# A change to a kernel

A Trainium2 kernel in raw Bass. Each change is traced through the code before it is run; then its result is given, and at the end why.

## The inputs

From the reference program:

~~~python
kernel_name = 'mk_cond_seq_d1_seqx_r4_af4df1'
~~~

The reference program's inputs, by name, type and shape:

~~~text
x: float32 [16, 256, 256]
cond_1024: float32 [16, 256]
L0_cond_ln_g: float32 [256]
L0_cond_ln_b: float32 [256]
L0_cond_Wg: float32 [256, 256]
L0_cond_bg: float32 [256]
L0_cond_Wb: float32 [256, 256]
L0_cond_bb: float32 [256]
L0_cond_Wqkv: float32 [768, 256]
L0_cond_bqkv: float32 [768]
L0_cond_Wp: float32 [256, 256]
L0_cond_bp: float32 [256]
L0_cond_W1: float32 [1024, 256]
L0_cond_b1: float32 [1024]
L0_cond_W2: float32 [256, 1024]
L0_cond_b2: float32 [256]
~~~

## The kernel

This version passes the check below.

~~~python
from contextlib import ExitStack
import concourse.bass as bass
from concourse import mybir
F32 = mybir.dt.float32
F32R = mybir.dt.float32r
F16 = mybir.dt.float16
BF16 = mybir.dt.bfloat16
ALU = mybir.AluOpType
ACT = mybir.ActivationFunctionType
AX = mybir.AxisListType
P = 128
B, N, D, H = 16, 256, 256, 16
HD = D // H
KT = D // P
TT = N // P
HH = H // 2
EPS = 1e-5
ROWS = 4 * HD + 2
VC = 2 * HD
LAG = 3
LEAD = 1
PR = 8
S_MT1, S_Q, S_K, S_MT0, S_AT, S_V, S_P, S_XT = 1, 2, 3, 7, 8, 8, 10, 13
WARM = 14
NSTK = 9
S_O1, S_O0 = 3, 11
def cond_block(nc, x, condT, vectors, WgT, WbT, WqkvT, WpT, bp, out):
    gb_dram = nc.dram_tensor("gb_rows", (B, 2 * D), F32, kind="Internal").ap()
    with ExitStack() as ctx:
        def sb(name, shape, dt=F32):
            return ctx.enter_context(nc.sbuf_tensor(name, shape, dt))
        def pb(name):
            return ctx.enter_context(nc.psum_tensor(name, [P, 512], F32))
        def sem(name):
            return ctx.enter_context(nc.semaphore(name))
        wqkv = sb("wqkv", [P, KT, 3 * D])
        wqkv_h = sb("wqkv_h", [P, KT, 3 * D], F32R)
        wqkv_l = sb("wqkv_l", [P, KT, 3 * D], F32R)
        wp = sb("wp", [P, KT, D])
        wp_h = sb("wp_h", [P, KT, D], F32R)
        wp_l = sb("wp_l", [P, KT, D], F32R)
        wg = sb("wg", [P, KT, D])
        wb = sb("wb", [P, KT, D])
        cond = sb("cond", [P, KT, B])
        vrows = sb("vrows", [7 * KT, P])
        vecs = sb("vecs", [P, 7, KT])
        row = sb("row", [1, 3 * D])
        row_l = sb("row_l", [1, 3 * D], F32R)
        rows = sb("rows", [P, 3 * D], F32R)
        ones_r = sb("ones_r", [P, N], F32R)
        ones = sb("ones", [P, P])
        ident = sb("ident", [P, P])
        zrows = sb("zrows", [2 * HH, N])
        zeros = sb("zeros", [P, 512], BF16)
        bv16 = sb("bv16", [P, KT])
        gT = sb("gT", [P, KT, B])
        bT = sb("bT", [P, KT, B])
        gfull = sb("gfull", [P, KT, B])
        bfull = sb("bfull", [P, KT, B])
        gbrow = sb("gbrow", [B, 2 * D])
        xa = sb("xa", [P, 2, TT, D])
        stats = sb("stats", [P, TT, 6])
        mv = sb("mv", [P, TT, 2])
        pause = sb("pause", [P, 1])
        vare = sb("vare", [P, 2, TT])
        rstd = sb("rstd", [P, 2, TT])
        minus_half = sb("minus_half", [P, 2, TT])
        xn = sb("xn", [P, TT, D])
        gcol = sb("gcol", [P, KT])
        bcol = sb("bcol", [P, KT])
        hT = sb("hT", [P, KT, N])
        hT_h = sb("hT_h", [P, 2, KT, N], F32R)
        hT_l = sb("hT_l", [P, 2, KT, N], F32R)
        qk_h = sb("qk_h", [P, 2, 2, 2, N], F32R)
        qk_l = sb("qk_l", [P, 2, 2, 2, N], F32R)
        qst = sb("qst", [P, 2, H, N], F32R)
        kst = sb("kst", [P, 2, H, N], F32R)
        v_st = sb("v_st", [P, 2, TT, H, VC])
        mx = sb("mx", [P, 2, 2, P])
        m_h = sb("m_h", [HH * TT, 2, P], F32R)
        m_l = sb("m_l", [HH * TT, 2, P], F32R)
        p32 = sb("p32", [P, PR, KT * N])
        oT = sb("oT", [P, 2, 2 * N])
        rec = sb("rec", [P, 2, TT, HH, 1])
        att = sb("att", [P, TT, D])
        aT_h = sb("aT_h", [P, KT, N], F32R)
        aT_l = sb("aT_l", [P, KT, N], F32R)
        xd = sb("xd", [P, 2, TT, D])
        gb = sb("gb", [P, 2, 2 * D])
        h1 = sb("h1", [P, TT, D])
        stats2 = sb("stats2", [P, TT, 6])
        mv2 = sb("mv2", [P, TT, 2])
        h1b = sb("h1b", [P, TT, D])
        y = sb("y", [P, 2, TT, D])
        st_ps = [pb("st0"), pb("st1")]
        sa_ps = [pb("sa0"), pb("sa1")]
        pv_ps = [pb("pv0"), pb("pv1")]
        m0, m1 = pb("m0"), pb("m1")
        small_in = sem("small_in")
        wqkv_in = sem("wqkv_in")
        wp_in = sem("wp_in")
        x_in = [sem("x_in0"), sem("x_in1")]
        xd_in = [sem("xd_in0"), sem("xd_in1")]
        stack_in = [[sem(f"stack_in{g}{p}") for p in range(2)] for g in range(2)]
        max_in = [[sem(f"max_in{g}{p}") for p in range(2)] for g in range(2)]
        ones_in = sem("ones_in")
        qk_row_in = sem("qk_row_in")
        out_row_in = sem("out_row_in")
        y_out = [sem("y_out0"), sem("y_out1")]
        gb_out = sem("gb_out")
        ident_zero = sem("ident_zero")
        ident_ready = sem("ident_ready")
        zeros_ready = sem("zeros_ready")
        pad_k_zero = sem("pad_k_zero")
        pad_1_zero = sem("pad_1_zero")
        rows_zero = sem("rows_zero")
        mx_zero = sem("mx_zero")
        pad_v_zero = sem("pad_v_zero")
        wqkvh_ready = sem("wqkvh_ready")
        wph_ready = sem("wph_ready")
        wqkvl_ready = sem("wqkvl_ready")
        wpl_ready = sem("wpl_ready")
        vecT_done = sem("vecT_done")
        vecs_ready = sem("vecs_ready")
        bv16_ready = sem("bv16_ready")
        gammaT_done = sem("gammaT_done")
        gT_ready = sem("gT_ready")
        gfull_ready = sem("gfull_ready")
        gbrow_done = sem("gbrow_done")
        gbrow_ready = sem("gbrow_ready")
        brow_done = sem("brow_done")
        brow_ready = sem("brow_ready")
        rowh_ready = sem("rowh_ready")
        rowl_ready = sem("rowl_ready")
        consts_ready = sem("consts_ready")
        v_step = sem("v_step")
        rstd_ready = sem("rstd_ready")
        xn_ready = sem("xn_ready")
        xnT_done = sem("xnT_done")
        hT_ready = sem("hT_ready")
        hTh_ready = sem("hTh_ready")
        hTl_ready = sem("hTl_ready")
        gcol_ready = sem("gcol_ready")
        q_done = sem("q_done")
        k_done = sem("k_done")
        qh_ready = sem("qh_ready")
        kh_ready = sem("kh_ready")
        ql_ready = sem("ql_ready")
        kl_ready = sem("kl_ready")
        v_done = sem("v_done")
        v_ready = sem("v_ready")
        sa_done = sem("sa_done")
        max_done = sem("max_done")
        mT_done = sem("mT_done")
        mh_ready = sem("mh_ready")
        ml_ready = sem("ml_ready")
        st_done = sem("st_done")
        exp_done = sem("exp_done")
        pv_done = sem("pv_done")
        oT_ready = sem("oT_ready")
        o_done = sem("o_done")
        rec_ready = sem("rec_ready")
        att_ready = sem("att_ready")
        attT_done = sem("attT_done")
        aTh_ready = sem("aTh_ready")
        aTl_ready = sem("aTl_ready")
        proj_done = sem("proj_done")
        h1_ready = sem("h1_ready")
        ln2_step = sem("ln2_step")
        h1b_ready = sem("h1b_ready")
        y_ready = sem("y_ready")
        def wait(eng, s, value):
            if value > 0:
                eng.wait_ge(s, value)
        def raw(ap):
            return ap.bitcast(F32)
        def has(a):
            return 0 <= a < B
        def first(a):
            return a == 0
        def half(a):
            return a // 2
        def par(a):
            return a % 2
        def steps(body, first=-2, last=B + 1):
            for b in range(first, last):
                body(b)
        x_t = x.rearrange("b (p t) d -> b p t d", p=P)
        out_t = out.rearrange("b (p t) d -> b p t d", p=P)
        block = ctx.enter_context(nc.Block())
        @block.sync
        def _(sp):
            sp.dma_start(xa[:, 0], x_t[0]).then_inc(x_in[0], 16)
            for dst, src in [
                (vrows[:], vectors),
                (cond[:], condT.rearrange("(k p) n -> p k n", p=P)),
                (wg[:], WgT.rearrange("(k p) n -> p k n", p=P)),
                (wb[:], WbT.rearrange("(k p) n -> p k n", p=P)),
                (row[:, 0:2 * D], vectors[4 * KT:6 * KT, :].rearrange("(a r) n -> a (r n)", a=1)),
                (row[:, 2 * D:3 * D], bp.rearrange("(a n) -> a n", a=1)),
            ]:
                sp.dma_start(dst, src).then_inc(small_in, 16)
            sp.dma_start(wqkv[:], WqkvT.rearrange("(k p) n -> p k n", p=P)).then_inc(wqkv_in, 16)
            sp.dma_start(xa[:, 1], x_t[1]).then_inc(x_in[1], 16)
            sp.dma_start(wp[:], WpT.rearrange("(k p) n -> p k n", p=P)).then_inc(wp_in, 16)
            sp.wait_ge(rowl_ready, 1)
            sp.dma_start(raw(rows[1:2, 0:2 * D]), raw(row_l[:, 0:2 * D])).then_inc(qk_row_in, 16)
            sp.wait_ge(consts_ready, 4)
            sp.wait_ge(pad_k_zero, 1)
            sp.wait_ge(pad_1_zero, 2)
            sp.dma_start(raw(kst[4 * HD:ROWS]).rearrange("r p h n -> r (p h n)"), ones[:]).then_inc(ones_in, 16)
            sp.wait_ge(gbrow_ready, 1)
            sp.dma_start(gb_dram, gbrow[:]).then_inc(gb_out, 16)
            sp.wait_ge(rowl_ready, 2)
            sp.dma_start(raw(rows[1:2, 2 * D:3 * D]), raw(row_l[:, 2 * D:3 * D])).then_inc(out_row_in, 16)
            sp.wait_ge(gb_out, 16)
            def stack(a, g, t):
                if not has(a):
                    return
                if first(a):
                    sp.wait_ge(pad_v_zero, 1)
                wait(sp, st_done, 16 * (a - 2) + HH * (g + 1))
                wait(sp, (ql_ready, kl_ready)[t], 1 * a + 1)
                s, p = stack_in[g][par(a)], par(a)
                dst, hi, lo = (qst, kst)[t], qk_h[:, p, t, g, :], qk_l[:, p, t, g, :]
                for r, src in enumerate((hi, lo, hi, lo) if t == 0 else (hi, hi, lo, lo)):
                    sp.dma_start(raw(dst[r * HD:(r + 1) * HD, p, g * HH:(g + 1) * HH, :]),
                                 raw(src)).then_inc(s, 16)
                if t == 0:
                    sp.dma_start(raw(qst[4 * HD:ROWS, p, g * HH:(g + 1) * HH, :]), zrows[:]).then_inc(s, 16)
            def maxima(a, g):
                if not has(a):
                    return
                wait(sp, ml_ready, 2 * a + g + 1)
                p = par(a)
                for r, m in ((0, m_h), (1, m_l)):
                    sp.dma_start(raw(qst[4 * HD + r:4 * HD + r + 1, p, g * HH:(g + 1) * HH, :])
                                 .rearrange("a h (t n) -> a (h t) n", t=TT),
                                 raw(m[:, g, :])).then_inc(max_in[g][p], 16)
            def step(b):
                stack(b + 1, 1, 0)
                stack(b + 1, 1, 1)
                maxima(b, 1)
                if has(b + 4):
                    wait(sp, xn_ready, 1 * (b + 2) + 1)
                    sp.dma_start(xa[:, par(b + 4)], x_t[b + 4]).then_inc(x_in[par(b + 4)], 16)
                stack(b + 2, 0, 0)
                maxima(b + 1, 0)
                stack(b + 2, 0, 1)
                if has(b):
                    wait(sp, y_ready, 1 * (b - 2) + 1)
                    sp.dma_start(xd[:, par(b)], x_t[b]).then_inc(xd_in[par(b)], 16)
                    sp.dma_start(gb[:, par(b)], gb_dram[b].rearrange("(a n) -> a n", a=1)
                                 .broadcast_to([P, 2 * D])).then_inc(xd_in[par(b)], 16)
                if has(b - 2):
                    wait(sp, y_ready, 1 * (b - 2) + 1)
                    sp.dma_start(out_t[b - 2], y[:, par(b - 2)]).then_inc(y_out[par(b - 2)], 16)
            steps(step, last=B + 2)
            for p in range(2):
                sp.wait_ge(y_out[p], 16 * (B // 2))
        @block.gpsimd
        def _(pool):
            pool.memset(ident[:], 0.0).then_inc(ident_zero, 1)
            pool.wait_ge(ident_zero, 1)
            pool.affine_select(out=ident[:], in_=ident[:], compare_op=ALU.not_equal, fill=1.0, base=0,
                               pattern=[[-1, P]], channel_multiplier=1).then_inc(ident_ready, 1)
            def step(b):
                for h in range(H):
                    if h == 4:
                        one, two = has(b + 3), has(b - 2)
                        if one:
                            wait(pool, v_step, 3 * (b + 3) + 3)
                            wait(pool, xn_ready, 1 * (b + 3))
                        if two:
                            wait(pool, ln2_step, 4 * (b - 2) + 3)
                            wait(pool, y_ready, 1 * (b - 2))
                        which = slice(0 if one else 1, 2 if two else 1)
                        pool.tensor_tensor(rstd[:, which], vare[:, which], minus_half[:, which],
                                           ALU.pow).then_inc(rstd_ready, 1)
                    if h == 1 and has(b - 2):
                        wait(pool, h1_ready, 1 * (b - 2) + 1)
                        wait(pool, y_ready, 1 * (b - 3) + 1)
                        pool.tensor_tensor(h1b[:], h1[:],
                                           gb[:, par(b - 2), D:2 * D].rearrange("p (a n) -> p a n", a=1)
                                           .broadcast_to([P, TT, D]), ALU.add).then_inc(h1b_ready, 1)
            pool.memset(raw(kst[:, 0]), 0.0).then_inc(pad_k_zero, 1)
            pool.memset(raw(rows[:]), 0.0).then_inc(rows_zero, 1)
            pool.memset(mx[:].rearrange("p a g c -> p (a g c)"), 0.0).then_inc(mx_zero, 1)
            step(-3)
            steps(step, last=B + 2)
        @block.scalar
        def _(act):
            def high_h(a, k):
                if not has(a):
                    return
                wait(act, xnT_done, 1 * a + 1)
                wait(act, v_done, 1 * (a - 2) + 1)
                nc.scalar.activation(hT_h[:, par(a), k, :], m0[:, k * N:(k + 1) * N], ACT.Identity,
                                     bias=bcol[:, k:k + 1], scale=gcol[:, k:k + 1]).then_inc(hTh_ready, 1)
            def high_max(a, g, ps):
                wait(act, mT_done, 2 * a + g + 1)
                wait(act, max_in[g][1 - par(a)], 32 * half(a - 1) + 32)
                nc.scalar.activation(m_h[:, g, :], ps[0:HH * TT, 0:P], ACT.Copy, scale=-1.0).then_inc(mh_ready, 1)
            def evict_out(a, g):
                if not has(a):
                    return
                wait(act, pv_done, 4 * a + 2 * g + 2)
                wait(act, o_done, 2 * (a - 1) + g + 1)
                nc.scalar.activation(oT[:, g, :], pv_ps[g][:], ACT.Copy).then_inc(oT_ready, 1)
            def step(b):
                for h in range(H):
                    if h == S_O1:
                        evict_out(b - 1, 1)
                    if h == S_O0:
                        evict_out(b, 0)
                    if h == S_Q + 4 and has(b + 2):
                        a = b + 2
                        wait(act, q_done, 1 * a + 1)
                        wait(act, stack_in[1][par(a)], 16 * NSTK * half(a))
                        wait(act, stack_in[0][par(a)], 16 * NSTK * half(a))
                        nc.scalar.activation(qk_h[:, par(a), 0].rearrange("p g n -> p (g n)"), m0[:],
                                             ACT.Copy).then_inc(qh_ready, 1)
                    if h == S_K + 4 and has(b + 2):
                        a = b + 2
                        wait(act, k_done, 1 * a + 1)
                        nc.scalar.activation(qk_h[:, par(a), 1].rearrange("p g n -> p (g n)"), m1[:],
                                             ACT.Copy).then_inc(kh_ready, 1)
                    if h == S_AT + 1 and has(b - 1):
                        wait(act, attT_done, 1 * (b - 1) + 1)
                        wait(act, proj_done, 1 * (b - 2) + 1)
                        nc.scalar.activation(aT_h[:].rearrange("p k n -> p (k n)"), m1[:],
                                             ACT.Copy).then_inc(aTh_ready, 1)
                    if h == S_V + 4 and has(b + 1):
                        a = b + 1
                        wait(act, v_done, 1 * a + 1)
                        wait(act, pv_done, 4 * (a - 1))
                        nc.scalar.activation(v_st[:, par(a), :, :, 0:HD],
                                             m0[:].rearrange("p (t h d) -> p t h d", t=TT, h=H),
                                             ACT.Copy).then_inc(v_ready, 1)
                    if h == S_MT1 + 1 and has(b):
                        high_max(b, 1, m1)
                    if h == S_MT0 + 1 and has(b + 1):
                        high_max(b + 1, 0, m0)
                    if h == S_XT + 1 and has(b + 3):
                        a = b + 3
                        wait(act, xnT_done, 1 * a + 1)
                        wait(act, gcol_ready, 1 * a + 1)
                        wait(act, hTl_ready, 1 * a)
                        for k in range(KT):
                            o = nc.scalar.activation(hT[:, k, :], m0[:, k * N:(k + 1) * N], ACT.Identity,
                                                     bias=bcol[:, k:k + 1], scale=gcol[:, k:k + 1])
                        o.then_inc(hT_ready, 1)
                    if h == 15:
                        high_h(b + 3, 0)
                        high_h(b + 3, 1)
                    if has(b):
                        i = 16 * b + h
                        wait(act, st_done, i + 1)
                        if h % 4 == 0:
                            wait(act, pv_done, 4 * b + h // 4 + 1 - PR // 4)
                        nc.scalar.activation(p32[:, h % PR, :], st_ps[h % 2][:], ACT.Exp).then_inc(exp_done, 1)
            act.wait_ge(consts_ready, 1)
            for pad in (kst, qst):
                nc.scalar.activation(pad[:, 1].rearrange("p h n -> p (h n)"),
                                     ones[:, 0:1].broadcast_to([P, H * N]), ACT.Copy, scale=0.0).then_inc(pad_1_zero, 1)
            act.wait_ge(wqkv_in, 16)
            nc.scalar.activation(wqkv_h[:], wqkv[:], ACT.Copy).then_inc(wqkvh_ready, 1)
            step(-3)
            act.wait_ge(wp_in, 16)
            nc.scalar.activation(wp_h[:], wp[:], ACT.Copy).then_inc(wph_ready, 1)
            steps(step)
        @block.vector
        def _(dve):
            def maximum(a, h):
                if not has(a):
                    return
                wait(dve, sa_done, 16 * a + h + 1)
                wait(dve, mT_done, 2 * (a - 2) + h // HH + 1)
                if first(a) and h == 0:
                    dve.wait_ge(mx_zero, 1)
                dve.tensor_reduce(mx[:, par(a), h // HH, (h % HH) * TT:(h % HH + 1) * TT],
                                  sa_ps[h % 2][:].rearrange("p (t n) -> p t n", t=TT),
                                  AX.X, ALU.max).then_inc(max_done, 1)
            def low_max(a, g):
                if not has(a):
                    return
                wait(dve, mh_ready, 2 * a + g + 1)
                dve.scalar_tensor_tensor(out=m_l[:, g, :], in0=(m0 if g == 0 else m1)[0:HH * TT, 0:P], scalar=-1.0,
                                         in1=m_h[:, g, :], op0=ALU.mult, op1=ALU.subtract).then_inc(ml_ready, 1)
            def normalise(a, g, stage):
                if not has(a):
                    return
                sums = pv_ps[g][:].rearrange("p (t h d) -> p t h d", t=TT, h=HH)
                if stage == 0:
                    wait(dve, o_done, 2 * a + g + 1)
                    dve.reciprocal(rec[:, g], sums[:, :, :, HD:HD + 1]).then_inc(rec_ready, 1)
                if stage == 1:
                    wait(dve, rec_ready, 2 * a + g + 1)
                    wait(dve, attT_done, 1 * (a - 1) + 1)
                    dve.tensor_tensor(att[:, :, g * P:(g + 1) * P].rearrange("p t (h d) -> p t h d", h=HH),
                                      sums[:, :, :, 0:HD], rec[:, g].broadcast_to([P, TT, HH, HD]),
                                      ALU.mult).then_inc(att_ready, 1)
            def low_qk(a, t, ps, hi_ready, lo_ready):
                if not has(a):
                    return
                wait(dve, hi_ready, 1 * a + 1)
                if t == 0:
                    wait(dve, stack_in[1][par(a)], 16 * NSTK * half(a))
                    wait(dve, stack_in[0][par(a)], 16 * NSTK * half(a))
                dve.tensor_tensor(qk_l[:, par(a), t].rearrange("p g n -> p (g n)"), ps[:],
                                  qk_h[:, par(a), t].rearrange("p g n -> p (g n)"),
                                  ALU.subtract).then_inc(lo_ready, 1)
            def norm1(a, stage):
                if not has(a):
                    return
                if stage == 0:
                    wait(dve, x_in[par(a)], 16 * (half(a) + 1))
                    for t in range(TT):
                        o = dve.bn_stats(stats[:, t, :], xa[:, par(a), t, :])
                    o.then_inc(v_step, 1)
                if stage == 1:
                    wait(dve, v_step, 3 * a + 1)
                    dve.memset(pause[:], 0.0)
                    for t in range(TT):
                        o = dve.bn_aggr(mv[:, t, :], stats[:, t, :])
                    o.then_inc(v_step, 1)
                if stage == 2:
                    wait(dve, v_step, 3 * a + 2)
                    dve.tensor_scalar(vare[:, 0], mv[:, :, 1], EPS, None, ALU.add).then_inc(v_step, 1)
                if stage == 3:
                    wait(dve, rstd_ready, 1 * a + 1)
                    wait(dve, xnT_done, 1 * a)
                    for t in range(TT):
                        o = dve.tensor_scalar(xn[:, t, :], xa[:, par(a), t, :], mv[:, t, 0:1], rstd[:, 0, t:t + 1],
                                              ALU.subtract, ALU.mult)
                    o.then_inc(xn_ready, 1)
                if stage == 4:
                    wait(dve, hTh_ready, 2 * a)
                    dve.tensor_copy(gcol[:], gfull[:, :, a])
                    dve.tensor_copy(bcol[:], bfull[:, :, a]).then_inc(gcol_ready, 1)
            def low_h(a, in_set_up=False):
                if not has(a) or first(a) != in_set_up:
                    return
                wait(dve, hTh_ready, 2 * a + 2)
                dve.tensor_tensor(hT_l[:, par(a)], hT[:], hT_h[:, par(a)], ALU.subtract).then_inc(hTl_ready, 1)
            def low_att(a):
                if not has(a):
                    return
                wait(dve, aTh_ready, 1 * a + 1)
                dve.tensor_tensor(aT_l[:].rearrange("p k n -> p (k n)"), m1[:],
                                  aT_h[:].rearrange("p k n -> p (k n)"), ALU.subtract).then_inc(aTl_ready, 1)
            def residual(a, stage):
                if not has(a):
                    return
                if stage == 0:
                    wait(dve, proj_done, 1 * a + 1)
                    wait(dve, xd_in[par(a)], 32 * (half(a) + 1))
                    wait(dve, h1b_ready, 1 * a)
                    dve.tensor_tensor(h1[:].rearrange("p t n -> p (t n)"), m1[:],
                                      xd[:, par(a)].rearrange("p t n -> p (t n)"), ALU.add).then_inc(h1_ready, 1)
                if stage == 1:
                    wait(dve, h1_ready, 1 * a + 1)
                    for t in range(TT):
                        o = dve.bn_stats(stats2[:, t, :], h1[:, t, :])
                    o.then_inc(ln2_step, 1)
                if stage == 2:
                    wait(dve, ln2_step, 4 * a + 1)
                    dve.memset(pause[:], 0.0)
                    for t in range(TT):
                        o = dve.bn_aggr(mv2[:, t, :], stats2[:, t, :])
                    o.then_inc(ln2_step, 1)
                if stage == 3:
                    wait(dve, ln2_step, 4 * a + 2)
                    dve.tensor_scalar(vare[:, 1], mv2[:, :, 1], EPS, None, ALU.add).then_inc(ln2_step, 1)
                if stage == 4:
                    wait(dve, y_out[par(a)], 16 * half(a))
                    for t in range(TT):
                        o = dve.scalar_tensor_tensor(out=y[:, par(a), t, :], in0=h1[:, t, :], scalar=mv2[:, t, 0:1],
                                                     in1=gb[:, par(a), 0:D], op0=ALU.subtract, op1=ALU.mult)
                    o.then_inc(ln2_step, 1)
                if stage == 5:
                    wait(dve, ln2_step, 4 * a + 4)
                    wait(dve, rstd_ready, 1 * a + 6)
                    wait(dve, h1b_ready, 1 * a + 1)
                    for t in range(TT):
                        o = dve.scalar_tensor_tensor(out=y[:, par(a), t, :], in0=y[:, par(a), t, :],
                                                     scalar=rstd[:, 1, t:t + 1], in1=h1b[:, t, :],
                                                     op0=ALU.mult, op1=ALU.add)
                    o.then_inc(y_ready, 1)
            def step(b):
                between = {
                    (0, 0): [lambda: residual(b - 2, 2)],
                    (0, 1): [lambda: low_h(b + 2), lambda: residual(b - 2, 3)],
                    (2, 0): [lambda: norm1(b + 3, 0), lambda: low_max(b, 1)],
                    (2, 1): [lambda: norm1(b + 3, 1)],
                    (4, 0): [lambda: residual(b - 2, 4), lambda: norm1(b + 3, 2)],
                    (5, 0): [lambda: normalise(b - 1, 1, 0)],
                    (5, 1): [lambda: normalise(b - 1, 1, 1)],
                    (6, 1): [lambda: low_qk(b + 2, 0, m0, qh_ready, ql_ready)],
                    (7, 1): [lambda: low_qk(b + 2, 1, m1, kh_ready, kl_ready)],
                    (8, 1): [lambda: low_max(b + 1, 0), lambda: residual(b - 2, 5)],
                    (9, 1): [lambda: low_att(b - 1)],
                    (11, 0): [lambda: norm1(b + 3, 3)],
                    (11, 1): [lambda: norm1(b + 3, 4)],
                    (13, 0): [lambda: normalise(b, 0, 0)],
                    (13, 1): [lambda: normalise(b, 0, 1)],
                    (14, 1): [lambda: residual(b - 1, 0)],
                    (15, 0): [lambda: residual(b - 1, 1)],
                }
                for h in range(H):
                    for part in between.get((h, 0), []):
                        part()
                    i = h + LEAD
                    maximum(b + 1 + i // H, i % H)
                    for part in between.get((h, 1), []):
                        part()
            dve.memset(ones[:], 1.0).then_inc(consts_ready, 1)
            dve.memset(minus_half[:], -0.5).then_inc(consts_ready, 1)
            dve.memset(raw(ones_r[:]), 1.0).then_inc(consts_ready, 1)
            dve.memset(zrows[:], 0.0).then_inc(consts_ready, 1)
            dve.memset(v_st[:, :, :, :, HD:VC].rearrange("p a t h d -> p (a t h) d"), D ** 0.5).then_inc(consts_ready, 1)
            dve.memset(raw(qst[:, 0]), 0.0).then_inc(pad_v_zero, 1)
            dve.memset(zeros[:], 0.0).then_inc(zeros_ready, 1)
            for stage in range(3):
                norm1(0, stage)
            dve.wait_ge(small_in, 16 * 6)
            dve.wait_ge(rows_zero, 1)
            dve.tensor_copy(rows[0:1, 0:2 * D], row[:, 0:2 * D]).then_inc(rowh_ready, 1)
            norm1(0, 3)
            dve.wait_ge(rowh_ready, 1)
            dve.tensor_tensor(row_l[:, 0:2 * D], row[:, 0:2 * D], rows[0:1, 0:2 * D],
                              ALU.subtract).then_inc(rowl_ready, 1)
            dve.wait_ge(vecT_done, 1)
            dve.tensor_copy(vecs[:].rearrange("p v k -> p (v k)"), pv_ps[0][:, 0:7 * KT]).then_inc(vecs_ready, 1)
            dve.wait_ge(vecs_ready, 1)
            dve.tensor_scalar(bv16[:], vecs[:, 6, :], D ** -0.5, None, ALU.mult).then_inc(bv16_ready, 1)
            dve.wait_ge(gammaT_done, 1)
            for k in range(KT):
                dve.tensor_scalar(gT[:, k, :], pv_ps[1][:, 16 * k:16 * k + B], vecs[:, 2, k:k + 1], None, ALU.add)
                o = dve.tensor_scalar(bT[:, k, :], pv_ps[1][:, 32 + 16 * k:32 + 16 * k + B], vecs[:, 3, k:k + 1],
                                      None, ALU.add)
            o.then_inc(gT_ready, 1)
            dve.wait_ge(gT_ready, 1)
            for k in range(KT):
                dve.tensor_scalar(gfull[:, k, :], gT[:, k, :], vecs[:, 0, k:k + 1], None, ALU.mult)
                o = dve.scalar_tensor_tensor(out=bfull[:, k, :], in0=gT[:, k, :], scalar=vecs[:, 1, k:k + 1],
                                             in1=bT[:, k, :], op0=ALU.mult, op1=ALU.add)
            o.then_inc(gfull_ready, 1)
            dve.wait_ge(gfull_ready, 1)
            norm1(0, 4)
            dve.wait_ge(wqkvh_ready, 1)
            dve.tensor_tensor(wqkv_l[:], wqkv[:], wqkv_h[:], ALU.subtract).then_inc(wqkvl_ready, 1)
            low_h(0, in_set_up=True)
            dve.wait_ge(gbrow_done, 1)
            dve.tensor_copy(gbrow[:], st_ps[0][0:B, :]).then_inc(gbrow_ready, 1)
            dve.wait_ge(wph_ready, 1)
            dve.tensor_tensor(wp_l[:], wp[:], wp_h[:], ALU.subtract).then_inc(wpl_ready, 1)
            out_bias = slice(2 * D, 3 * D)
            dve.wait_ge(brow_done, 1)
            dve.tensor_copy(row[:, out_bias], st_ps[1][0:1, 0:D]).then_inc(brow_ready, 1)
            dve.wait_ge(brow_ready, 1)
            dve.tensor_copy(rows[0:1, out_bias], row[:, out_bias]).then_inc(rowh_ready, 1)
            dve.wait_ge(rowh_ready, 2)
            dve.tensor_tensor(row_l[:, out_bias], row[:, out_bias], rows[0:1, out_bias],
                              ALU.subtract).then_inc(rowl_ready, 1)
            steps(step, last=B + 2)
        @block.tensor
        def _(pe):
            def mm(o, l, r, start, stop):
                return nc.tensor.matmul(o, l, r, start=start, stop=stop)
            def parts(o, l_h, l_l, r_h, r_l, k, bias=None):
                if bias and k == 0:
                    mm(o, *bias, True, False)
                for n, (l, r) in enumerate(((l_h, r_h), (l_l, r_h), (l_h, r_l))):
                    last = mm(o, l, r, not bias and k == 0 and n == 0, k == KT - 1 and n == 2)
                return last
            def project_qk(a, t, ps, done, quarter):
                p, g, k = par(a), quarter // KT, quarter % KT
                c = t * D + g * P
                o = parts(ps[:, g * N:(g + 1) * N], wqkv_h[:, k, c:c + P], wqkv_l[:, k, c:c + P],
                          hT_h[:, p, k, :], hT_l[:, p, k, :], k, (rows[:, c:c + P], ones_r[:]))
                if quarter == 3:
                    o.then_inc(done, 1)
            def project_v(a, quarter):
                p, t, k = par(a), quarter // KT, quarter % KT
                o = parts(m0[:, t * D:(t + 1) * D], hT_h[:, p, k, t * P:(t + 1) * P],
                          hT_l[:, p, k, t * P:(t + 1) * P], wqkv_h[:, k, 2 * D:3 * D],
                          wqkv_l[:, k, 2 * D:3 * D], k)
                if quarter == 3:
                    o.then_inc(v_done, 1)
            def project_out(quarter):
                t, k = quarter // KT, quarter % KT
                o = parts(m1[:, t * D:(t + 1) * D], aT_h[:, k, t * P:(t + 1) * P],
                          aT_l[:, k, t * P:(t + 1) * P], wp_h[:, k, :], wp_l[:, k, :], k,
                          (ones_r[:, 0:P], rows[:, 2 * D:3 * D]))
                if quarter == 3:
                    o.then_inc(proj_done, 1)
            def scores_max(a, h):
                if not has(a):
                    return
                p = par(a)
                if first(a) and h == 0:
                    pe.wait_ge(ones_in, 16)
                    pe.wait_ge(pad_k_zero, 1)
                    pe.wait_ge(pad_1_zero, 2)
                    pe.wait_ge(pad_v_zero, 1)
                if h % HH == 0:
                    wait(pe, stack_in[h // HH][p], 16 * NSTK * (half(a) + 1))
                wait(pe, max_done, 16 * a + h - 1)
                for t in range(TT):
                    o = mm(sa_ps[h % 2][:, t * N:(t + 1) * N], qst[:, p, h, t * P:(t + 1) * P],
                           kst[:, p, h, :], True, True)
                o.then_inc(sa_done, 1)
            def scores(b, h):
                p = par(b)
                if first(b) and h < 2:
                    pe.wait_ge(brow_ready, 1)
                if h % HH == 0:
                    wait(pe, max_in[h // HH][p], 32 * (half(b) + 1))
                wait(pe, exp_done, 16 * b + h - 1)
                for t in range(TT):
                    o = mm(st_ps[h % 2][:, t * N:(t + 1) * N], kst[:, p, h, t * P:(t + 1) * P],
                           qst[:, p, h, :], True, True)
                o.then_inc(st_done, 1)
            def weigh(b, q):
                p, g, c = par(b), q // 2, q % 2 * N
                wait(pe, exp_done, 16 * b + 4 * q + 4)
                if q == 0:
                    wait(pe, v_ready, 1 * b + 1)
                if q % 2 == 0:
                    wait(pe, att_ready, 2 * b + g - 1)
                for k in range(TT):
                    for j in range(4):
                        h = 4 * q + j
                        o = mm(pv_ps[g][32 * j:32 * j + VC, c:c + N], v_st[:, p, k, h, :],
                               p32[:, h % PR, k * N:(k + 1) * N], k == 0, k == TT - 1)
                o.then_inc(pv_done, 1)
            def out_by_token(a, g):
                if not has(a):
                    return
                wait(pe, oT_ready, 2 * a + g + 1)
                for t in range(TT):
                    for c in range(2):
                        o = nc.tensor.transpose(pv_ps[g][:, t * N + c * P:t * N + (c + 1) * P],
                                                oT[:, g, c * N + t * P:c * N + (t + 1) * P], ident[:])
                o.then_inc(o_done, 1)
            def warm_up(n):
                for _ in range(n):
                    mm(sa_ps[1][:], zeros[:, 0:P], zeros[:], True, True)
            def transpose_max(a, g, ps):
                if not has(a):
                    return
                wait(pe, max_done, 16 * a + HH * (g + 1))
                nc.tensor.transpose(ps[:, 0:P], mx[:, par(a), g, :], ident[:]).then_inc(mT_done, 1)
            def step(b):
                for h in range(H):
                    if h == H - LEAD and first(b + 2):
                        pe.wait_ge(zeros_ready, 1)
                        warm_up(WARM)
                    if has(b):
                        scores(b, h)
                    i = h + LEAD
                    scores_max(b + 1 + i // H, i % H)
                    a, j = (b, h - LAG) if h >= LAG else (b - 1, h - LAG + H)
                    if has(a) and j % 4 == 3:
                        weigh(a, j // 4)
                    if h == S_O1 + 1:
                        out_by_token(b - 1, 1)
                    if h == S_O0 + 1:
                        out_by_token(b, 0)
                    if h == S_MT1 and has(b):
                        if has(b - 2):
                            wait(pe, h1_ready, 1 * (b - 2) + 1)
                        else:
                            wait(pe, kl_ready, b + 2)
                        transpose_max(b, 1, m1)
                    if S_Q <= h < S_Q + 4 and has(b + 2):
                        if h == S_Q:
                            wait(pe, hTl_ready, 1 * (b + 2) + 1)
                        project_qk(b + 2, 0, m0, q_done, h - S_Q)
                    if S_K <= h < S_K + 4 and has(b + 2):
                        if h == S_K:
                            wait(pe, ml_ready, 2 * b + 2)
                        project_qk(b + 2, 1, m1, k_done, h - S_K)
                    if h == S_MT0 and has(b + 1):
                        wait(pe, ql_ready, (1 * (b + 2) + 1) if has(b + 2) else B)
                        transpose_max(b + 1, 0, m0)
                    if h == S_AT and has(b - 1):
                        wait(pe, att_ready, 2 * (b - 1) + 2)
                        wait(pe, kl_ready, (1 * (b + 2) + 1) if has(b + 2) else B)
                        for t in range(TT):
                            for k in range(KT):
                                o = nc.tensor.transpose(m1[:, k * N + t * P:k * N + (t + 1) * P],
                                                        att[:, t, k * P:(k + 1) * P], ident[:])
                        o.then_inc(attT_done, 1)
                    if S_V <= h < S_V + 4 and has(b + 1):
                        if h == S_V:
                            wait(pe, ml_ready, 2 * (b + 1) + 1)
                            wait(pe, hTl_ready, 1 * (b + 1) + 1)
                        project_v(b + 1, h - S_V)
                    if S_P <= h < S_P + 4 and has(b - 1):
                        if h == S_P and first(b - 1):
                            pe.wait_ge(out_row_in, 16)
                            pe.wait_ge(wpl_ready, 1)
                        if h == S_P:
                            wait(pe, aTl_ready, 1 * (b - 1) + 1)
                        project_out(h - S_P)
                    if h == S_XT and has(b + 3):
                        wait(pe, xn_ready, 1 * (b + 3) + 1)
                        wait(pe, v_ready, 1 * (b + 1) + 1)
                        for t in range(TT):
                            for k in range(KT):
                                o = nc.tensor.transpose(m0[:, k * N + t * P:k * N + (t + 1) * P],
                                                        xn[:, t, k * P:(k + 1) * P], ident[:])
                        o.then_inc(xnT_done, 1)
            pe.wait_ge(small_in, 16 * 6)
            pe.wait_ge(ident_ready, 1)
            nc.tensor.transpose(pv_ps[0][:, 0:7 * KT], vrows[:], ident[0:7 * KT, 0:7 * KT]).then_inc(vecT_done, 1)
            for w, c in ((wg, 0), (wb, 32)):
                for m in range(KT):
                    for k in range(KT):
                        o = mm(pv_ps[1][:, c + 16 * m:c + 16 * m + B], w[:, k, m * P:(m + 1) * P], cond[:, k, :],
                               k == 0, k == KT - 1)
            o.then_inc(gammaT_done, 1)
            step(-3)
            pe.wait_ge(gfull_ready, 1)
            for i, w in enumerate((gfull, bfull)):
                for k in range(KT):
                    o = nc.tensor.transpose(st_ps[0][0:B, (2 * i + k) * P:(2 * i + k + 1) * P], w[:, k, :],
                                            ident[:])
            o.then_inc(gbrow_done, 1)
            pe.wait_ge(wp_in, 16)
            pe.wait_ge(bv16_ready, 1)
            for k in range(KT):
                mm(st_ps[1][0:1, 0:D], bv16[:, k:k + 1], wp[:, k, :], k == 0, False)
            mm(st_ps[1][0:1, 0:D], ones[0:1, 0:1], row[:, 2 * D:3 * D], False, True).then_inc(brow_done, 1)
            pe.wait_ge(wqkvl_ready, 1)
            pe.wait_ge(qk_row_in, 16)
            pe.wait_ge(consts_ready, 5)
            steps(step)
def kernel(**inputs):
    import concourse.bacc as bacc
    import numpy as np
    from concourse.bass_utils import run_bass_kernel_spmd
    nc = bacc.Bacc("TRN2", target_bir_lowering=False, num_devices=1)
    get = lambda name: np.asarray(inputs["L0_cond_" + name])
    def by_kind(w):
        w = w.reshape((H, HD, 3) + w.shape[1:])
        qk = np.moveaxis(w[:, :, :2].reshape((2, HH, HD, 2) + w.shape[3:]), 3, 0)
        return np.concatenate([np.swapaxes(qk, 2, 3).reshape((2 * D,) + w.shape[3:]),
                               w[:, :, 2].reshape((D,) + w.shape[3:])])
    arrays = {
        "x": np.asarray(inputs["x"]),
        "condT": np.asarray(inputs["cond_1024"]).T,
        "vectors": np.concatenate([get("ln_g"), get("ln_b"), get("bg"), get("bb"),
                                   by_kind(get("bqkv"))]).reshape(7 * KT, P),
        "WgT": get("Wg").T,
        "WbT": get("Wb").T,
        "WqkvT": by_kind(get("Wqkv")).T,
        "WpT": get("Wp").T, "bp": get("bp"),
    }
    arrays = {name + "_dram": np.ascontiguousarray(a) for name, a in arrays.items()}
    args = [nc.dram_tensor(name, a.shape, mybir.dt.from_np(a.dtype), kind="ExternalInput").ap()
            for name, a in arrays.items()]
    args.append(nc.dram_tensor("out_dram", (B, N, D), F32, kind="ExternalOutput").ap())
    cond_block(nc, *args)
    result = run_bass_kernel_spmd(nc, [arrays], core_ids=[0])
    return result.results[0]["out_dram"]
~~~

## The check

Each version is built for the chip and then run in the instruction-level simulator with its race detector on. The run must end, and the outputs must be finite and agree with the reference within bounds. A version can fail by a data race, a semaphore race, a deadlock, NaN or inf, wrong values, a read of memory that it has not written, or a refusal by the build. The simulator fills memory that was never written with NaN and refuses most reads of bytes that still belong to an earlier tile. The race detector takes semaphore waits and drains, with what follows from them, as order. Queue order serves between TensorE's matmuls and transposes, except in the row-tile case below; on another engine it does not order a compute instruction's write after an earlier compute instruction's read, whatever the distance. It also counts as data races, when nothing orders them, two engines on one PSUM bank and 32-partition quadrant, reads included; two matmuls from different row tiles of one tiling mode into one bank and quadrant; and two Pool instructions in which different Q7 cores both read or both write the same 16 partitions, the cores being counted from each operand's start partition. A wait on an engine's compute instruction covers its earlier compute instructions. Most reads of SBUF or PSUM bytes last written under another tensor's name are refused, padding included.

## Change 1, to the kernel above

~~~diff
--- before.py
+++ after.py
@@ -169,6 +169,7 @@
         ln2_step = sem("ln2_step")
         h1b_ready = sem("h1b_ready")
         y_ready = sem("y_ready")
+        y_step = sem("y_step")
         def wait(eng, s, value):
             if value > 0:
                 eng.wait_ge(s, value)
@@ -264,19 +265,51 @@
             pool.wait_ge(ident_zero, 1)
             pool.affine_select(out=ident[:], in_=ident[:], compare_op=ALU.not_equal, fill=1.0, base=0,
                                pattern=[[-1, P]], channel_multiplier=1).then_inc(ident_ready, 1)
+            def norm_x(a):
+                wait(pool, rstd_ready, 1 * a + 1)
+                wait(pool, xnT_done, 1 * a)
+                for t in range(TT):
+                    o = pool.tensor_scalar(xn[:, t, :], xa[:, par(a), t, :], mv[:, t, 0:1], rstd[:, 0, t:t + 1],
+                                           ALU.subtract, ALU.mult)
+                o.then_inc(xn_ready, 1)
+            def norm_y(a):
+                rows_y = lambda c: gb[:, par(a), c * D:(c + 1) * D].rearrange("p (a n) -> p a n", a=1) \
+                    .broadcast_to([P, TT, D])
+                wait(pool, rstd_ready, 1 * a + 6)
+                wait(pool, y_out[par(a)], 16 * half(a))
+                for t in range(TT):
+                    o = pool.tensor_scalar(y[:, par(a), t, :], h1[:, t, :], mv2[:, t, 0:1], rstd[:, 1, t:t + 1],
+                                           ALU.subtract, ALU.mult)
+                o.then_inc(y_step, 1)
+                wait(pool, y_step, 2 * a + 1)
+                pool.tensor_tensor(y[:, par(a)], y[:, par(a)], rows_y(0), ALU.mult).then_inc(y_step, 1)
+                wait(pool, y_step, 2 * a + 2)
+                wait(pool, h1b_ready, 1 * a + 1)
+                pool.tensor_tensor(y[:, par(a)], y[:, par(a)], h1b[:], ALU.add).then_inc(y_ready, 1)
+            def low_h(a):
+                if not has(a):
+                    return
+                wait(pool, hTh_ready, 2 * a + 2)
+                pool.tensor_tensor(hT_l[:, par(a)], hT[:], hT_h[:, par(a)], ALU.subtract).then_inc(hTl_ready, 1)
             def step(b):
                 for h in range(H):
+                    if h == 0 and not first(b + 2):
+                        low_h(b + 2)
                     if h == 4:
                         one, two = has(b + 3), has(b - 2)
                         if one:
                             wait(pool, v_step, 3 * (b + 3) + 3)
                             wait(pool, xn_ready, 1 * (b + 3))
                         if two:
-                            wait(pool, ln2_step, 4 * (b - 2) + 3)
+                            wait(pool, ln2_step, 3 * (b - 2) + 3)
                             wait(pool, y_ready, 1 * (b - 2))
                         which = slice(0 if one else 1, 2 if two else 1)
                         pool.tensor_tensor(rstd[:, which], vare[:, which], minus_half[:, which],
                                            ALU.pow).then_inc(rstd_ready, 1)
+                    if h == 5 and has(b + 3) and not first(b + 3):
+                        norm_x(b + 3)
+                    if h == 6 and has(b - 2):
+                        norm_y(b - 2)
                     if h == 1 and has(b - 2):
                         wait(pool, h1_ready, 1 * (b - 2) + 1)
                         wait(pool, y_ready, 1 * (b - 3) + 1)
@@ -438,9 +471,7 @@
                     wait(dve, hTh_ready, 2 * a)
                     dve.tensor_copy(gcol[:], gfull[:, :, a])
                     dve.tensor_copy(bcol[:], bfull[:, :, a]).then_inc(gcol_ready, 1)
-            def low_h(a, in_set_up=False):
-                if not has(a) or first(a) != in_set_up:
-                    return
+            def low_h(a):
                 wait(dve, hTh_ready, 2 * a + 2)
                 dve.tensor_tensor(hT_l[:, par(a)], hT[:], hT_h[:, par(a)], ALU.subtract).then_inc(hTl_ready, 1)
             def low_att(a):
@@ -455,7 +486,7 @@
                 if stage == 0:
                     wait(dve, proj_done, 1 * a + 1)
                     wait(dve, xd_in[par(a)], 32 * (half(a) + 1))
-                    wait(dve, h1b_ready, 1 * a)
+                    wait(dve, y_ready, 1 * a)
                     dve.tensor_tensor(h1[:].rearrange("p t n -> p (t n)"), m1[:],
                                       xd[:, par(a)].rearrange("p t n -> p (t n)"), ALU.add).then_inc(h1_ready, 1)
                 if stage == 1:
@@ -464,43 +495,27 @@
                         o = dve.bn_stats(stats2[:, t, :], h1[:, t, :])
                     o.then_inc(ln2_step, 1)
                 if stage == 2:
-                    wait(dve, ln2_step, 4 * a + 1)
+                    wait(dve, ln2_step, 3 * a + 1)
                     dve.memset(pause[:], 0.0)
                     for t in range(TT):
                         o = dve.bn_aggr(mv2[:, t, :], stats2[:, t, :])
                     o.then_inc(ln2_step, 1)
                 if stage == 3:
-                    wait(dve, ln2_step, 4 * a + 2)
+                    wait(dve, ln2_step, 3 * a + 2)
                     dve.tensor_scalar(vare[:, 1], mv2[:, :, 1], EPS, None, ALU.add).then_inc(ln2_step, 1)
-                if stage == 4:
-                    wait(dve, y_out[par(a)], 16 * half(a))
-                    for t in range(TT):
-                        o = dve.scalar_tensor_tensor(out=y[:, par(a), t, :], in0=h1[:, t, :], scalar=mv2[:, t, 0:1],
-                                                     in1=gb[:, par(a), 0:D], op0=ALU.subtract, op1=ALU.mult)
-                    o.then_inc(ln2_step, 1)
-                if stage == 5:
-                    wait(dve, ln2_step, 4 * a + 4)
-                    wait(dve, rstd_ready, 1 * a + 6)
-                    wait(dve, h1b_ready, 1 * a + 1)
-                    for t in range(TT):
-                        o = dve.scalar_tensor_tensor(out=y[:, par(a), t, :], in0=y[:, par(a), t, :],
-                                                     scalar=rstd[:, 1, t:t + 1], in1=h1b[:, t, :],
-                                                     op0=ALU.mult, op1=ALU.add)
-                    o.then_inc(y_ready, 1)
             def step(b):
                 between = {
                     (0, 0): [lambda: residual(b - 2, 2)],
-                    (0, 1): [lambda: low_h(b + 2), lambda: residual(b - 2, 3)],
+                    (0, 1): [lambda: residual(b - 2, 3)],
                     (2, 0): [lambda: norm1(b + 3, 0), lambda: low_max(b, 1)],
                     (2, 1): [lambda: norm1(b + 3, 1)],
-                    (4, 0): [lambda: residual(b - 2, 4), lambda: norm1(b + 3, 2)],
+                    (4, 0): [lambda: norm1(b + 3, 2)],
                     (5, 0): [lambda: normalise(b - 1, 1, 0)],
                     (5, 1): [lambda: normalise(b - 1, 1, 1)],
                     (6, 1): [lambda: low_qk(b + 2, 0, m0, qh_ready, ql_ready)],
                     (7, 1): [lambda: low_qk(b + 2, 1, m1, kh_ready, kl_ready)],
-                    (8, 1): [lambda: low_max(b + 1, 0), lambda: residual(b - 2, 5)],
+                    (8, 1): [lambda: low_max(b + 1, 0)],
                     (9, 1): [lambda: low_att(b - 1)],
-                    (11, 0): [lambda: norm1(b + 3, 3)],
                     (11, 1): [lambda: norm1(b + 3, 4)],
                     (13, 0): [lambda: normalise(b, 0, 0)],
                     (13, 1): [lambda: normalise(b, 0, 1)],
@@ -550,7 +565,7 @@
             norm1(0, 4)
             dve.wait_ge(wqkvh_ready, 1)
             dve.tensor_tensor(wqkv_l[:], wqkv[:], wqkv_h[:], ALU.subtract).then_inc(wqkvl_ready, 1)
-            low_h(0, in_set_up=True)
+            low_h(0)
             dve.wait_ge(gbrow_done, 1)
             dve.tensor_copy(gbrow[:], st_ps[0][0:B, :]).then_inc(gbrow_ready, 1)
             dve.wait_ge(wph_ready, 1)
~~~

### Trace

1. The diff, hunk by hunk.
- New semaphore `y_step`.
- Pool gains `norm_x` (reads `xa`, `mv`, `rstd[:,0]`; writes `xn`; increments `xn_ready`), `norm_y` (reads `h1`, `mv2`, `rstd[:,1]`, `gb`, `h1b`; writes `y`; increments `y_step`, `y_ready`) and `low_h` (reads `hT`, `hT_h`; writes `hT_l`; increments `hTl_ready`).
- Pool `step`: `low_h(b+2)` at h=0, `norm_x(b+3)` at h=5, `norm_y(b-2)` at h=6; the `ln2_step` wait becomes `3*(b-2)+3`.
- DVE `low_h` loses its guard.
- DVE `residual`: stage 0 waits on `y_ready >= a` instead of `h1b_ready >= a`; `ln2_step` counts 3 per item; stages 4 and 5 go.
- DVE table drops `low_h`, residual 4 and 5, and `norm1` stage 3.
- Set-up calls `low_h(0)`.

2. Legality. All new Pool operands are SBUF tensors of 128 partitions starting at partition 0, so each Q7 core stays on its own 16 partitions and no PSUM is touched. Pool `low_h` reads `hT_h` and writes `hT_l` as `F32R` without `raw()`. The earlier Pool accesses to `F32R` tensors (`kst`, `rows`) go through `raw`. The Trainium skill does not say whether GpSimd may write float32r. This stays an open build risk.

3. Semaphore counts.
- `ln2_step`: stages 1, 2, 3 give 3a+1, 3a+2, 3a+3, matching all three waits.
- `rstd_ready`: one pow per Pool step from b=-3, so step b makes the count b+4. `norm_x(b+3)` wants a+1 = b+4. `norm_y(b-2)` wants a+6 = b+4. For a=15, b=17 gives 21, and `last=B+2` runs b to 17.
- `y_step`: 2a+1 and 2a+2 after its two increments.
- `xn_ready`: DVE gives 1 for a=0, Pool gives a+1 for a≥1. Pool's first increment follows its wait `xn_ready >= 1` at step -2, h=4.
- `hTl_ready`: DVE gives 1, Pool starts at step -1 with a=1 after `hTh_ready >= 4`. ACT `high_h(1)` follows its own wait `hTl_ready >= 1`. The two incrementers are ordered.

4. `xn` and `xa`. `norm_x(a)` keeps the waits of the removed stage 3: `rstd_ready` and `xnT_done >= a`, the latter covering PE's read of the previous `xn`. The `xa` load is covered through DVE `x_in`, `v_step`, the pow and `rstd_ready`. The SP reload of `xa` for b+4 waits `xn_ready >= b+3`, which is `norm_x(b+2)` complete (at b=-2, DVE's set-up `norm1(0,3)`), itself after DVE's `bn_stats` read. Closed.

5. `mv` is single-buffered and its reader is now Pool. The next writer is DVE `bn_aggr(mv...)` for a+1 at step b+1, slot (2,1), whose only wait is `v_step >= 3(a+1)+1`. Here a=b+3. Does DVE learn of `norm_x(a)` before that?
- DVE `norm1(a,4)` waits `hTh_ready >= 2a`, item a-1 only.
- `norm_x(a)` leads to `xn_ready`, then PE transposes at step b, h=13 (`wait(pe, xn_ready, b+4)`). PE's next `scores_max(b+1, 15)` at h=14 increments `sa_done`, and DVE `maximum(b+1, 15)` at its h=14 waits `sa_done >= 16(b+1)+16`. That orders it when `has(b+1)`, b from -1.
- Step b=-2, a=1: `has(-1)` is false. At PE h=15, i=16, `scores_max(0,0)` runs after the transposes of item 1 at h=13. DVE h=15 `maximum(0,0)` waits `sa_done >= 1`. This precedes `bn_aggr` for item 2 in step -1.
- Last writer is a+1=15 at step 12, covered by step 11. `mv` is ordered throughout.

6. `hT` and `hT_l`. ACT rewrites `hT` for a after `hTl_ready >= a`, which covers Pool's read. `hTh_ready >= 2a+2` covers ACT's earlier `hT` write. The write of `hT_l[par a]` against PE `project_v(a-2)`: `high_h` waits `v_done >= a-1`, and Pool follows `high_h`. The one wait of DVE's `low_h`, `hTh_ready >= 2a+2`, is kept.

7. `h1`. Readers are now Pool `h1b` add, Pool `norm_y` and DVE `bn_stats`. DVE's rewrite for a waits `y_ready >= a`, the last instruction of `norm_y(a-1)`, which follows `y_step` and `h1b_ready` waits. `norm_y(a)` reads `h1(a)` after the pow, which waited `ln2_step >= 3a+3`. The next line of doubt is `mv2`: `bn_aggr` for a+1 follows residual stage 0 of a+1, which waited `y_ready >= a+1`, so the Pool read is finished.

8. `rstd` and `vare`. The pow at step b rewrites `rstd[:,0]` after `xn_ready >= b+3` and `rstd[:,1]` after `y_ready >= b-2`; these are semaphore waits, so the same-engine write-after-read is ordered. First trip b=2: `rstd[:,1]` has no earlier reader, but steps before it write only slice 0:1. DVE's removed `rstd_ready` waits used to order the `vare` rewrites after the pow.
- `vare[:,0]` for a+1 at step b+1 (4,0): the pow of step b precedes `norm_x(a)`, chained as in step 5. For a=0, set-up `norm1(0,3)` still waits `rstd_ready >= 1`.
- `vare[:,1]` for a+1: after `y_ready >= a+1`, which follows the pow.
- `minus_half`: the first pow waits `v_step >= 3`, after DVE's memset.

9. `y`, `gb`, `h1b`, `xd`. `norm_y` waits `y_out[par a] >= 16*half(a)` before writing `y`; for a=2 that is 16, the store of item 0. `gb(a)` is known through `xd_in`, DVE stage 0, `h1_ready`. SP reloads `gb` and `xd` for b after `y_ready >= b-1`, covering Pool's reads of item b-2. Pool `h1b` for a waits `y_ready >= a`. The in-place steps on `y` are separated by `y_step` waits; the two t-slices are disjoint.

10. Deadlock. Pool order in step b: `low_h(b+2)`, `h1b(b-2)`, pow, `norm_x(b+3)`, `norm_y(b-2)`.
- `low_h(b+2)` needs ACT step b-1, h=15; PE step b, h=2 then waits on it. Forward only.
- The pow needs DVE step b (4,0), which passes `low_max(b,1)` and maxima needing PE h≤4; PE needs only `low_h`, earlier on Pool.
- `norm_x(b+3)` needs `xnT_done >= b+3`, PE step b-1, h=13.
- `norm_y(b-2)` needs the SP store of b-4, last in SP step b-2, which waited `y_ready >= b-3` from Pool step b-1. SP step b-2 also waits on `stack(b,0,·)`, PE/DVE step b-2 work, and `xn_ready >= b+1`, Pool step b-3.
- DVE step b (14,1) waits `y_ready >= b-1`, Pool step b, which needs DVE only up to (4,0).
- Set-up: Pool step -2 pow needs DVE step -2 (4,0), reached after set-up, which needs no Pool step beyond -3; `first(0)` skips Pool `low_h` at b=-2.
- SP step b blocks on `y_ready >= b-1` after issuing `maxima(b+1,0)` and `stack(b+2,0,·)`; Pool step b needs none of the later DMAs. No cycle appears.

11. Values. Before: (h1−mean)·g·rstd + h1b. After: ((h1−mean)·rstd)·g + h1b, equal up to fp32 rounding. `rows_y(0)` is `gb[..., 0:D]`, the same columns. `hT_l` is a small residual, so its rounding on another engine matters little.

12. Weighing. No race, count error or cycle follows from the printed lines. The riskiest new access is DVE's rewrite of `mv` against Pool's `norm_x` read, closed by `wait(pe, xn_ready, 1 * (b + 3) + 1)` followed by DVE's `sa_done` wait. The remaining risk is a build refusal of the Pool `tensor_tensor` with float32r output, which the printed lines do not decide. The forecast is a pass.

Verdict before the run: it passes the check (chance of passing: 77 in 100).

### Result

The version failed with a data race.

~~~text
PsumBankConflict: PSUM bank conflict (core 0): PE WRITE(m0) and the earlier Activation READ(m0) both use PSUM bank 6, partitions 0-31, and nothing orders them: the earlier instruction is Activation instruction #9 and engine PE is only synchronized with Activation instructions through #8.
Prior Instruction I-1079 : ACT Activation wait:S[q_done]>=1 out=[dt.float32r@qk_h_set:[[2048, 128], [1, 512]]] in=[dt.float32@m0_set:[[512, 128], [1, 512]], 0, 1, 0] func=ActivationFunctionType.Copy  update:S[qh_ready]++1
Current Instruction I-3776 :  PE Matmult wait:S[xn_ready]>=2 out=[dt.float32@m0_set:[[512, 128], [1, 128]]] in=[dt.float32@ident_set:[[128, 128], [1, 128]], dt.float32@xn_set:[[512, 128], [1, 128]]] start_tensor_calc=True stop_tensor_calc=True is_transpose=True tile_size=(128, 128) tile_position=(0, 0) 
~~~

## Trying a fix

PE's transpose into `m0`, waiting for `xn_ready` at 2, is item 1 at step -2, h=13. The earlier reader is ACT's copy of item 0's q from `m0`, whose wait is `q_done` at 1. At that step `has(b + 1)` is false, so the `ql_ready` wait at `S_MT0` is skipped, and `v_ready` is asked for 0. Before, DVE's stage 3 at slot (11, 0) raised `xn_ready` after `low_qk` at (6, 1), which waits `qh_ready` and reads `m0` itself. Removing `norm1(b + 3, 3)` from that table and raising `xn_ready` in Pool's `norm_x` cut this order. PE needs both reads finished; a `ql_ready` wait before the transposes gives both. `m1` at step -1 stays covered, since `scores_max(0, 0)` waits for stacks issued after `kl_ready`.

~~~diff
--- before.py
+++ after.py
@@ -724,4 +724,5 @@
                         wait(pe, xn_ready, 1 * (b + 3) + 1)
                         wait(pe, v_ready, 1 * (b + 1) + 1)
+                        wait(pe, ql_ready, 1 * (b + 2) + 1)
                         for t in range(TT):
                             for k in range(KT):
~~~

At b=-2 the new wait asks for `ql_ready` at 1, which follows ACT's copy and DVE's own read of `m0`; at b=-3 it asks for 0, and later steps already waited at `S_MT0`. No cycle arises, because `low_qk(0, 0)` needs only `q_done`, raised at PE h=5. The other users of `xn_ready`, `hTl_ready` and `y_ready` keep an order through other waits, so a hidden second fault is the remaining risk, and a pass is likely. Chance of passing: 88 in 100.

The patched version passed the check.

The run confirms that the wait on `ql_ready` closes the conflict and that no second fault shows; the patched version was not run on a chip. It cures the fault and adds no order beyond the two reads: `qh_ready` alone would leave DVE's read open. Only the overlap of item 1's transposes with ACT's copy and `low_qk` goes, which the kernel before change 1 did not allow either. The forecast's "needs only `q_done`" is false: `low_qk` waits for ACT's `qh_ready`, and DVE's earlier `norm1(1, 0)` needs `x_in[1]`.

## Why change 1 failed

The check's own rule decides: two engines on one PSUM bank and quadrant need an order, reads included, and a wait on an engine's compute instruction covers that engine's earlier compute instructions and what those had waited for, but none of its later ones.

A chip could be harmed (not run): in PE's queue only seven k matmuls and the wait on `xn_ready` separate `q_done` from the transposes. The Trainium skill, "PSUM — Partial Sum Buffer", states that such an overlap raises a collision error and mostly gives readers wrong data.

The trace in hindsight. Step 4 stopped short: "`norm_x(a)` keeps the waits of the removed stage 3 ... Closed." That holds for `xn` and `xa`. It compared the waits in front of the moved block and followed SP's wait on `xn_ready`, but never asked what PE's wait on it had taught PE of DVE's earlier instructions. Pool's own waits before `norm_x(1)` reach DVE only up to slot (4, 0).

Step 2's "no PSUM is touched" holds for Pool's operands, but no later step listed the users of `m0`. Step 5 reached the exact spot, "Step b=-2, a=1: `has(-1)` is false", and followed only `mv` forward from the transposes.

Step 12's "No race" is therefore false. The float32r doubt of steps 2 and 12 was not the fault: the version built and ran in the simulator. The counts of steps 3 and 7 recount correctly. Step 10 has one slip: `y_ready >= b-3` is raised by `norm_y(b-4)` in Pool step b-2, not b-1. The true step is earlier, so its finding of no cycle is not harmed, and the patched version ran to its end.

To carry over. When the instruction that increments a semaphore moves to another engine, list every waiter on it and check each buffer or PSUM bank that the waiter then reads or writes, since the old engine's earlier instructions, and what they had waited for, are now covered only where another order reaches them. Evaluate the waiter's other guards on the first and last trips too, where `has` is false or the count falls to 0.
